# A change to a kernel

A Trainium2 kernel in raw Bass. Each change is traced through the code before it is run; then its result is given, and at the end why.

## The inputs

From the reference program:

~~~python
kernel_name = 'mk_adj_resnorm_d4_adj_r2_22e05a'
~~~

The reference program's inputs, by name, type and shape:

~~~text
x: float32 [4096, 128]
adj: float32 [4096, 4096]
L0_gnn_W_self: float32 [128, 128]
L0_gnn_W_neigh: float32 [128, 128]
L1_gnn_kernel: float32 [128, 128]
L1_gnn_bias: float32 [128]
L2_gnn_W1: float32 [128, 128]
L2_gnn_b1: float32 [128]
L2_gnn_W2: float32 [128, 128]
L2_gnn_b2: float32 [128]
L3_gnn_W: float32 [128, 128]
L3_gnn_b: float32 [128]
~~~

## The kernel

This version passes the check below. Lines that stand in the diff are not repeated here, as marked.

~~~python
import concourse.bass as bass
from concourse import mybir
from contextlib import ExitStack
def kernel_body(
    nc: bass.Bass,
    adj_tiles: bass.AP,
    x_blocks: bass.AP,
    x_t: bass.AP,
    W_self: bass.AP,
    W_neigh: bass.AP,
    L1_kernel: bass.AP,
    L1_bias: bass.AP,
    W1: bass.AP,
    b1: bass.AP,
    W2: bass.AP,
    b2: bass.AP,
    L3_W: bass.AP,
    L3_b: bass.AP,
    out: bass.AP,
):
    fp32 = mybir.dt.float32
    fp32r = mybir.dt.float32r
    ALU = mybir.AluOpType
    ACT = mybir.ActivationFunctionType
    P = 128
    D = x_t.shape[0]
    N = x_t.shape[1]
    CHUNKS, TILES = adj_tiles.shape[0], adj_tiles.shape[1]
    CW = N // CHUNKS
    BPC = CW // P
    BPT = 2
# ... lines 32 to 93 stand in the diff
            return ctx.enter_context(nc.sbuf_tensor(name, shape, dt))
        def pb(name, shape):
            return ctx.enter_context(nc.psum_tensor(name, shape, fp32))
        def sem(name):
            return ctx.enter_context(nc.semaphore(name))
# ... lines 99 to 109 stand in the diff
        w_l1 = sb("w_l1", [P, D])
        w_1 = sb("w_1", [P, D])
        w_2 = sb("w_2", [P, D])
        w_3 = sb("w_3", [P, D])
        b_l1 = sb("b_l1", [P, D])
        b_1 = sb("b_1", [P, D])
        b_2 = sb("b_2", [P, D])
        b_3 = sb("b_3", [P, D])
        ident = sb("ident", [P, P])
        ones = sb("ones", [P, 1])
        minus_half = sb("minus_half", [P, BPC])
        xt = sb("xt", [P, CW])
        t_agg = sb("t_agg", [P, 2, CW])
        t_y = sb("t_y", [P, 2, CW])
# ... lines 124 to 138 stand in the diff
                   (b_2[:], b2.rearrange("d o -> (d o)").partition_broadcast(P)),
                   (b_3[:], L3_b.partition_broadcast(P))]
        W_OF = [w_neigh, w_l1, w_1, w_2, w_3, w_3]
        B_OF = [None, b_l1, b_1, b_2, b_3, b_3]
        x_loaded = [sem(f"x_loaded{k}") for k in range(CHUNKS)]
        raw_loaded = [sem(f"raw_loaded{s}") for s in range(RAW)]
        w_loaded = sem("w_loaded")
        xt_loaded = sem("xt_loaded")
        stored = sem("stored")
        ident_zeroed = sem("ident_zeroed")
        ident_ready = sem("ident_ready")
        ones_ready = sem("ones_ready")
        half_ready = sem("half_ready")
        w_res_ready = sem("w_res_ready")
        hi_ready = sem("hi_ready")
        lo_ready = sem("lo_ready")
        f_done = sem("f_done")
        e_done = sem("e_done")
        deg_step = sem("deg_step")
# ... lines 158 to 166 stand in the diff
        res_ready = sem("res_ready")
        zb_ready = sem("zb_ready")
        silu_ready = sem("silu_ready")
        y_ready = sem("y_ready")
        stats_ready = sem("stats_ready")
        moments_ready = sem("moments_ready")
# ... lines 173 to 179 stand in the diff
        block = ctx.enter_context(nc.Block())
        def cols(t, c):
            return t[:, c * CW:(c + 1) * CW]
        def op_cols(t, p, c):
            return t[:, p % 2, c * CW:(c + 1) * CW]
        def op_block(t, p, j):
# ... lines 186 to 197 stand in the diff
            g = SPLIT_STEP[s]
            if g in EARLY_NO:
                eng.wait_ge(e_done, EARLY_NO[g] + 1)
            else:
# ... lines 202 to 242 stand in the diff
                for b in range(BPT):
                    j = k * BPC + h * BPT + b
                    a_hi = adj_hi[:, s % SPLIT, b * CW:(b + 1) * CW]
                    nc.tensor.matmul(bank, op_block(op_hi, p, j), a_hi, start=first and b == 0, stop=False)
                    nc.tensor.matmul(bank, op_block(op_lo, p, j), a_hi, start=False, stop=False)
# ... lines 248 to 426 stand in the diff
                        wait_split_used(act, s - SPLIT)
                    nc.scalar.copy(adj_hi[:, s % SPLIT, :], raw[:, g % RAW, :]).then_inc(hi_ready, 1)
            act.wait_ge(stored, 16 * CHUNKS)
        @block.vector
        def _(dve):
            def split_x(k):
# ... lines 433 to 527 stand in the diff
                        nc.vector.tensor_tensor(lo, cols(x_rows, c), hi, ALU.subtract).then_inc(op_ready, 1)
                    if p == 2:
                        nc.vector.scalar_tensor_tensor(out=lo, in0=y, scalar=0.0, in1=hi, op0=ALU.max,
                                                       op1=ALU.subtract).then_inc(op_ready, 1)
# ... lines 532 to 558 stand in the diff
            pool.wait_ge(ident_zeroed, 1)
            nc.gpsimd.affine_select(out=ident[:], in_=ident[:], compare_op=ALU.not_equal, fill=1.0, base=0,
                                    pattern=[[-1, P]], channel_multiplier=1).then_inc(ident_ready, 1)
            nc.gpsimd.memset(ones[:], 1.0).then_inc(ones_ready, 1)
# ... lines 563 to 570 stand in the diff
    import concourse.bacc as _bacc
    from concourse import mybir as _mybir
    from concourse.bass_utils import run_bass_kernel_spmd as _run
    P, CW, BPT = 128, 512, 2
    x, adj = _np.asarray(x), _np.asarray(adj)
    n, d = x.shape
    tiles = adj.T.reshape(n // (BPT * P), BPT, P, n // CW, CW).transpose(3, 0, 2, 1, 4)
    arrays = {
        "adj_tiles": tiles.reshape(n // CW, n // (BPT * P), P, BPT * CW),
        "x_blocks": x.reshape(n // P, P, d).transpose(1, 0, 2).reshape(P, n * d // P),
        "x_t": x.T,
        "W_self": L0_gnn_W_self, "W_neigh": L0_gnn_W_neigh, "L1_kernel": L1_gnn_kernel,
        "L1_bias": _np.asarray(L1_gnn_bias).reshape(d, 1), "W1": L2_gnn_W1,
        "b1": _np.asarray(L2_gnn_b1).reshape(d, 1), "W2": L2_gnn_W2, "b2": _np.asarray(L2_gnn_b2).reshape(d, 1),
        "L3_W": L3_gnn_W, "L3_b": _np.asarray(L3_gnn_b),
    }
    arrays = {name: _np.ascontiguousarray(a) for name, a in arrays.items()}
    nc = _bacc.Bacc("TRN2", target_bir_lowering=False, num_devices=1)
    args = [nc.dram_tensor(name, a.shape, _mybir.dt.from_np(a.dtype), kind="ExternalInput").ap()
            for name, a in arrays.items()]
    args.append(nc.dram_tensor("out", (n, d), _mybir.dt.float32, kind="ExternalOutput").ap())
    kernel_body(nc, *args)
    r = _run(nc, [arrays], core_ids=[0])
    return r.results[0]["out"]
~~~

## The check

Each version is built for the chip and then run in the instruction-level simulator with its race detector on. The run must end, and the outputs must be finite and agree with the reference within bounds. A version can fail by a data race, a semaphore race, a deadlock, NaN or inf, wrong values, a read of memory that it has not written, or a refusal by the build. The simulator fills memory that was never written with NaN and refuses most reads of bytes that still belong to an earlier tile.

## Change 1, to the kernel above

~~~diff
--- before.py
+++ after.py
@@ -32,62 +32,83 @@
     TW = BPT * CW
     PASSES = 6
     LAST = PASSES - 1
-    RAW = 7
-    SPLIT = 7
-    F_BANKS = 4
+    RAW = 8
+    SPLIT = 8
+    BANKS = 6
     EPS = 1e-5
     NORM = [0, 1, 3, 5]
     FIRST_ORDER = (
-        [(i, q, False) for i in range(3) for q in range(8)]
-        + [(3, 3, False), (3, 4, False), (3, 0, True), (3, 5, False), (3, 1, True), (3, 6, False), (3, 2, True),
-           (3, 7, False)]
-        + [(4, 4, False), (4, 0, True), (4, 5, False), (4, 1, True), (4, 6, False), (4, 2, True), (4, 7, False),
-           (4, 3, True)]
-        + [(5, 5, False), (5, 0, True), (5, 1, True), (5, 6, False), (5, 2, True), (5, 3, True), (5, 7, False),
-           (5, 4, True)]
-        + [(6, 6, False), (6, 0, True), (6, 1, True), (6, 2, True), (6, 7, False), (6, 3, True), (6, 4, True),
-           (6, 5, True)]
-        + [(7, 7, False)] + [(7, q, True) for q in range(7)]
+        [(0, i, q, False) for q in range(8) for i in (0, 1)]
+        + [(0, 2, q, False) for q in range(8)]
+        + [(0, 3, 3, False), (0, 3, 4, False), (0, 3, 5, False), (0, 3, 0, True), (0, 3, 6, False), (0, 3, 1, True),
+           (0, 3, 7, False), (0, 3, 2, True)]
+        + [(0, 4, 4, False), (0, 4, 0, True), (0, 4, 5, False), (0, 4, 1, True), (0, 4, 6, False), (0, 4, 2, True),
+           (0, 4, 7, False), (0, 4, 3, True)]
+        + [(0, 5, 5, False), (0, 5, 0, True), (0, 5, 1, True), (0, 5, 6, False), (0, 5, 2, True), (0, 5, 3, True),
+           (0, 5, 7, False), (0, 5, 4, True)]
+        + [(0, 6, 6, False), (0, 6, 0, True), (0, 6, 1, True), (0, 6, 2, True), (0, 6, 7, False), (0, 6, 3, True),
+           (0, 6, 4, True), (0, 6, 5, True)]
+        + [(0, 7, 7, False), (0, 7, 0, True), (0, 7, 1, True), (1, 2, 2, False), (0, 7, 2, True), (0, 7, 3, True),
+           (1, 3, 3, False), (0, 7, 4, True), (0, 7, 5, True), (1, 4, 4, False), (0, 7, 6, True)]
     )
     NEXT_ORDER = (
-        [(1, 1, False), (2, 1, False), (2, 2, False), (3, 3, False), (0, 0, False), (1, 0, False), (4, 4, False),
-         (2, 0, False), (5, 5, False), (5, 6, False)]
-        + [(3, q, True) for q in range(3)] + [(5, 7, False)]
-        + [(4, q, True) for q in range(4)] + [(6, 6, False)]
-        + [(5, q, True) for q in range(5)] + [(6, 7, False)]
-        + [(6, q, True) for q in range(6)] + [(7, 7, False)]
-        + [(7, q, True) for q in range(7)]
+        [(0, 1, 1, False), (0, 2, 1, False), (0, 5, 5, False), (0, 5, 6, False), (0, 5, 7, False)]
+        + [(0, 0, 0, False), (0, 6, 6, False), (0, 1, 0, False), (0, 6, 7, False), (0, 2, 0, False), (0, 7, 7, False)]
+        + [(0, i, q, True) for i in range(3, 7) for q in range(i)]
+        + [(0, 7, 0, True), (0, 7, 1, True), (1, 2, 2, False), (0, 7, 2, True), (0, 7, 3, True), (1, 3, 3, False),
+           (0, 7, 4, True), (0, 7, 5, True), (1, 4, 4, False), (0, 7, 6, True)]
     )
-    def order(p):
-        if p == 0:
-            return FIRST_ORDER
-        return [(i, q, e and p < LAST) for i, q, e in NEXT_ORDER]
     def chunk(p, i):
         return i if p % 2 == 0 else CHUNKS - 1 - i
-    STEPS = [(p, i, q, h, e, p == 0 and not e) for p in range(PASSES) for i, q, e in order(p) for h in range(2)]
+    STEPS = [(s + ahead, chunk(s + ahead, i), chunk(s + ahead, q), h, early and s < LAST, s == 0 and not early
+              and ahead == 0)
+             for s in range(PASSES) for ahead, i, q, early in (FIRST_ORDER if s == 0 else NEXT_ORDER)
+             if s + ahead < PASSES for h in range(2)]
     TOTAL = len(STEPS)
-    FINISHED_AT = {}
-    BEGUN_AT = {}
-    EARLY_FROM = {}
-    EARLY_TO = {}
+    BEGUN = {}
+    ENDED = {}
     SPLIT_NO = {}
     EARLY_NO = {}
-    for g, (p, i, q, h, e, whole) in enumerate(STEPS):
-        n = p * CHUNKS + i
-        FINISHED_AT[n] = g
-        BEGUN_AT.setdefault(n, g)
-        if e:
-            EARLY_TO[n] = g
-            EARLY_FROM.setdefault(n, g)
-            EARLY_NO[g] = len(EARLY_NO)
+    DEG_NO = {}
+    BANK = {}
+    BEFORE = {}
+    FINISH = []
+    last_of = {}
+    for g, (p, r, k, h, e, whole) in enumerate(STEPS):
+        last_of[p, r] = g
+    free = [(b, None) for b in range(BANKS)]
+    for g, (p, r, k, h, e, whole) in enumerate(STEPS):
+        if p == 0:
+            DEG_NO[g] = len(DEG_NO)
         if not whole:
             SPLIT_NO[g] = len(SPLIT_NO)
+        if e:
+            EARLY_NO[g] = len(EARLY_NO)
+        for key in [(p, r)] + [(p + 1, r)] * e:
+            if key not in BANK:
+                BANK[key], BEFORE[key] = free.pop(0)
+                BEGUN[key] = (g, key[0] - p)
+            if last_of[key] == g:
+                ENDED[key] = g
+                free.append((BANK[key], key))
+                FINISH.append(key)
+    FINISH_NO = {key: m for m, key in enumerate(FINISH)}
     SPLIT_STEP = list(SPLIT_NO)
-    EARLY_CHUNKS = list(EARLY_TO)
-    CHUNK_STEPS = 2 * CHUNKS
-    def has_part(n):
-        p, i = n // CHUNKS, n % CHUNKS
-        return p > 0 and (p - 1) * CHUNKS + CHUNKS - 1 - i in EARLY_TO
+    DEG_LAST = {r: [g for g in DEG_NO if STEPS[g][1] == r][-1] for r in range(CHUNKS)}
+    RESIDUAL_FROM = max(g for g in DEG_NO) + 1
+    DEG_FIRST = {r: [g for g in DEG_NO if STEPS[g][1] == r][0] for r in range(CHUNKS)}
+    DEG_ROWS_AT = 1
+    Z_AT = 3
+    SUM_AT = 8
+    RDEG_AT = 8
+    BIAS_AT = 9
+    SILU_AT = 10
+    NORM_AT = 11
+    OP_HI_AT = 12
+    OP_AT = 13
+    TAIL = 14
+    X_SPLIT_AT = 34
+    ROWS_STEP = [6, 14] + [ENDED[0, r - 1] + 11 for r in range(2, CHUNKS)]
     ctx = ExitStack()
     with ctx:
         def sb(name, shape, dt=fp32):
@@ -99,11 +120,10 @@
         op_hi = sb("op_hi", [P, 2, N], fp32r)
         op_lo = sb("op_lo", [P, 2, N], fp32r)
         x_rows = sb("x_rows", [P, N])
-        part = sb("part", [P, N])
         raw = sb("raw", [P, RAW, TW])
         adj_hi = sb("adj_hi", [P, SPLIT, TW], fp32r)
         adj_lo = sb("adj_lo", [P, SPLIT, TW], fp32r)
-        deg_part = sb("deg_part", [P, TW])
+        deg_part = sb("deg_part", [P, 2, TW])
         deg_sum = sb("deg_sum", [P, CW])
         w_res = sb("w_res", [P, D])
         w_neigh = sb("w_neigh", [P, D])
@@ -124,15 +144,13 @@
         t_x = sb("t_x", [P, CW])
         t_aux = sb("t_aux", [P, CW])
         rdeg = sb("rdeg", [P, BPC])
-        stats = sb("stats", [P, BPC, 6])
-        moments = sb("moments", [P, BPC, 2])
-        var_eps = sb("var_eps", [P, BPC])
-        rstd = sb("rstd", [P, BPC])
-        shift = sb("shift", [P, BPC])
-        f_acc = pb("f_acc", [P, F_BANKS, CW])
-        e_acc = pb("e_acc", [P, CW])
+        stats = sb("stats", [P, 2, BPC, 6])
+        moments = sb("moments", [P, 2, BPC, 2])
+        var_eps = sb("var_eps", [P, 2, BPC])
+        rstd = sb("rstd", [P, 2, BPC])
+        shift = sb("shift", [P, 2, BPC])
+        acc = pb("acc", [P, BANKS, CW])
         z_rows = pb("z_rows", [P, 2, CW])
-        p_deg = pb("p_deg", [P, CW])
         WEIGHTS = [(w_res[:], W_self), (w_neigh[:], W_neigh), (w_l1[:], L1_kernel), (w_1[:], W1), (w_2[:], W2),
                    (w_3[:], L3_W), (b_l1[:], L1_bias.rearrange("d o -> (d o)").partition_broadcast(P)),
                    (b_1[:], b1.rearrange("d o -> (d o)").partition_broadcast(P)),
@@ -158,9 +176,8 @@
         deg_ready = sem("deg_ready")
         rows_done = sem("rows_done")
         rows_out = sem("rows_out")
-        agg0_out = sem("agg0_out")
         agg_out = sem("agg_out")
-        part_out = sem("part_out")
+        deg_rows_done = sem("deg_rows_done")
         z_done = sem("z_done")
         deg_clip = sem("deg_clip")
         rdeg_ready = sem("rdeg_ready")
@@ -173,7 +190,7 @@
         var_ready = sem("var_ready")
         rstd_ready = sem("rstd_ready")
         shift_ready = sem("shift_ready")
-        norm0_ready = sem("norm0_ready")
+        edge_norm_ready = sem("edge_norm_ready")
         norm_ready = sem("norm_ready")
         op_hi_ready = sem("op_hi_ready")
         op_ready = sem("op_ready")
@@ -186,12 +203,10 @@
             return t[:, p % 2, j * P:(j + 1) * P]
         def rows4(t):
             return t.rearrange("p (b d) -> p b d", b=BPC)
-        def norm_no(n):
-            return NORM.index(n // CHUNKS) * CHUNKS + n % CHUNKS
+        def norm_no(m):
+            return NORM.index(m // CHUNKS) * CHUNKS + m % CHUNKS
         def op_no(p, k):
-            return p * CHUNKS + (k if p == 0 else chunk(p - 1, k))
-        def early_wait(n):
-            return EARLY_NO[EARLY_TO[n]] + 1
+            return k if p == 0 else CHUNKS + FINISH_NO[p - 1, k]
         def wait_raw(eng, g):
             eng.wait_ge(raw_loaded[g % RAW], 16 * (g // RAW + 1))
         def wait_split_used(eng, s):
@@ -202,41 +217,40 @@
                 eng.wait_ge(f_done, g + 1)
         @block.sync
         def _(sp):
-            for g, (p, i, q, h, e, whole) in enumerate(STEPS):
+            def load_x(k):
+                sp.dma_start(cols(x_rows, k), cols(x_blocks, k)).then_inc(x_loaded[k], 16)
+            for g, (p, r, k, h, e, whole) in enumerate(STEPS):
+                if g % 4 == 0 and g // 4 < CHUNKS:
+                    load_x(g // 4)
                 if g >= RAW:
                     before = g - RAW
                     if STEPS[before][5]:
                         sp.wait_ge(f_done, before + 1)
                     else:
                         sp.wait_ge(lo_ready, SPLIT_NO[before] + 1)
-                    if STEPS[before][0] == 0:
-                        sp.wait_ge(deg_step, before + 1)
-                sp.dma_start(raw[:, g % RAW, :], adj_tiles[chunk(p, i), 2 * chunk(p, q) + h]).then_inc(
-                    raw_loaded[g % RAW], 16)
+                    if before in DEG_NO:
+                        sp.wait_ge(deg_step, DEG_NO[before] + 1)
+                sp.dma_start(raw[:, g % RAW, :], adj_tiles[r, 2 * k + h]).then_inc(raw_loaded[g % RAW], 16)
         @block.tensor
         def _(pe):
-            def finish(g, p, i, q, h, whole):
-                n = p * CHUNKS + i
-                bank = f_acc[:, i % F_BANKS, :]
-                first = BEGUN_AT[n] == g
-                last_step = FINISHED_AT[n] == g
-                if first and n >= F_BANKS:
-                    before = n - F_BANKS
-                    if before < CHUNKS:
-                        pe.wait_ge(agg0_out, before + 1)
-                    else:
-                        pe.wait_ge(agg_out, before - CHUNKS + 1)
-                k = chunk(p, q)
-                if whole:
-                    pe.wait_ge(x_loaded[k], 16)
-                    wait_raw(pe, g)
-                    for b in range(BPT):
-                        j = k * BPC + h * BPT + b
-                        last = nc.tensor.matmul(bank, x_rows[:, j * P:(j + 1) * P],
-                                                raw[:, g % RAW, b * CW:(b + 1) * CW],
-                                                start=first and b == 0, stop=last_step and b == BPT - 1)
-                    last.then_inc(f_done, 1)
-                    return
+            def begin(key, g):
+                first = BEGUN[key][0] == g
+                if first and BEFORE[key] is not None:
+                    pe.wait_ge(agg_out, FINISH_NO[BEFORE[key]] + 1)
+                return first
+            def whole_step(g, p, r, k, h):
+                first, ends = begin((p, r), g), ENDED[p, r] == g
+                bank = acc[:, BANK[p, r], :]
+                pe.wait_ge(x_loaded[k], 16)
+                wait_raw(pe, g)
+                for b in range(BPT):
+                    j = k * BPC + h * BPT + b
+                    last = nc.tensor.matmul(bank, x_rows[:, j * P:(j + 1) * P], raw[:, g % RAW, b * CW:(b + 1) * CW],
+                                            start=first and b == 0, stop=ends and b == BPT - 1)
+                last.then_inc(f_done, 1)
+            def split_step(g, p, r, k, h, done):
+                first, ends = begin((p, r), g), ENDED[p, r] == g
+                bank = acc[:, BANK[p, r], :]
                 s = SPLIT_NO[g]
                 pe.wait_ge(op_ready, op_no(p, k) + 1)
                 pe.wait_ge(hi_ready, s + 1)
@@ -248,179 +262,143 @@
                 pe.wait_ge(lo_ready, s + 1)
                 for b in range(BPT):
                     j = k * BPC + h * BPT + b
-                    last = nc.tensor.matmul(bank, op_block(op_hi, p, j),
-                                            adj_lo[:, s % SPLIT, b * CW:(b + 1) * CW],
-                                            start=False, stop=last_step and b == BPT - 1)
-                last.then_inc(f_done, 1)
-            def early(g, p, i, q, h):
-                n = p * CHUNKS + i
-                s = SPLIT_NO[g]
-                first = EARLY_FROM[n] == g
-                if first and EARLY_CHUNKS.index(n) > 0:
-                    pe.wait_ge(part_out, EARLY_CHUNKS.index(n))
-                k = chunk(p, q)
-                pe.wait_ge(op_ready, op_no(p + 1, k) + 1)
-                for b in range(BPT):
-                    j = k * BPC + h * BPT + b
-                    a_hi = adj_hi[:, s % SPLIT, b * CW:(b + 1) * CW]
-                    a_lo = adj_lo[:, s % SPLIT, b * CW:(b + 1) * CW]
-                    nc.tensor.matmul(e_acc[:], op_block(op_hi, p + 1, j), a_hi, start=first and b == 0, stop=False)
-                    nc.tensor.matmul(e_acc[:], op_block(op_lo, p + 1, j), a_hi, start=False, stop=False)
-                    last = nc.tensor.matmul(e_acc[:], op_block(op_hi, p + 1, j), a_lo, start=False,
-                                            stop=EARLY_TO[n] == g and b == BPT - 1)
-                last.then_inc(e_done, 1)
-            def rows_of_x(c):
+                    last = nc.tensor.matmul(bank, op_block(op_hi, p, j), adj_lo[:, s % SPLIT, b * CW:(b + 1) * CW],
+                                            start=False, stop=ends and b == BPT - 1)
+                last.then_inc(done, 1)
+            def rows_of_x(m):
                 pe.wait_ge(w_res_ready, 1)
-                pe.wait_ge(xt_loaded, 16 * (c + 1))
-                if c > 0:
-                    pe.wait_ge(rows_out, c)
+                pe.wait_ge(xt_loaded, 16 * (m + 1))
+                if m > 0:
+                    pe.wait_ge(rows_out, m)
                 for b in range(BPC):
                     last = nc.tensor.matmul(z_rows[:, 1, b * D:(b + 1) * D], xt[:, b * P:(b + 1) * P], w_res[:],
                                             start=True, stop=True)
                 last.then_inc(rows_done, 1)
-            def times_weight(n):
-                p = n // CHUNKS
+            def degrees(m):
+                pe.wait_ge(deg_ready, m + 1)
+                if m > 0:
+                    pe.wait_ge(y_ready, BPC * m)
+                for b in range(BPC):
+                    last = nc.tensor.matmul(z_rows[:, 0, b:b + 1], deg_sum[:, b * P:(b + 1) * P], ones[:], start=True,
+                                            stop=True)
+                last.then_inc(deg_rows_done, 1)
+            def times_weight(m):
+                p = FINISH[m][0]
+                pe.wait_ge(agg_out, m + 1)
+                bank = z_rows[:, 0 if p == 0 else m % 2, :]
                 if p == 0:
-                    pe.wait_ge(deg_ready, n + 1)
-                    pe.wait_ge(agg0_out, n + 1)
-                    if n > 0:
-                        pe.wait_ge(y_ready, BPC * n)
-                    for b in range(BPC):
-                        nc.tensor.matmul(p_deg[:, b:b + 1], deg_sum[:, b * P:(b + 1) * P], ones[:], start=True,
-                                         stop=True)
-                    bank = z_rows[:, 0, :]
+                    pe.wait_ge(deg_clip, m + 1)
+                elif m == CHUNKS:
+                    pe.wait_ge(y_ready, BPC * CHUNKS)
+                elif m == CHUNKS + 1:
+                    pe.wait_ge(rows_out, CHUNKS)
                 else:
-                    pe.wait_ge(agg_out, n - CHUNKS + 1)
-                    if n == CHUNKS:
-                        pe.wait_ge(y_ready, BPC * CHUNKS)
-                    elif n == CHUNKS + 1:
-                        pe.wait_ge(rows_out, CHUNKS)
-                    else:
-                        pe.wait_ge(zb_ready, n - CHUNKS - 1)
-                    bank = z_rows[:, n % 2, :]
+                    pe.wait_ge(zb_ready, m - CHUNKS - 1)
                 for b in range(BPC):
-                    last = nc.tensor.matmul(bank[:, b * D:(b + 1) * D], t_agg[:, n % 2, b * P:(b + 1) * P],
+                    last = nc.tensor.matmul(bank[:, b * D:(b + 1) * D], t_agg[:, m % 2, b * P:(b + 1) * P],
                                             W_OF[p][:], start=True, stop=True)
                 last.then_inc(z_done, 1)
-            due = None
-            g = 0
-            for p in range(PASSES):
-                for v, (i, q, e) in enumerate(order(p)):
-                    for h in range(2):
-                        finish(g + h, p, i, q, h, STEPS[g + h][5])
-                    if due is not None:
-                        times_weight(due)
-                        due = None
-                    if p == 0 and v == 2:
+            for g in range(0, TOTAL + 2 * Z_AT, 2):
+                for m, key in enumerate(FINISH):
+                    if g < TOTAL + 2 and key[0] == 0 and g - ENDED[key] == DEG_ROWS_AT:
+                        degrees(m)
+                    if g - ENDED[key] == Z_AT:
+                        times_weight(m)
+                if g in ROWS_STEP:
+                    if g == ROWS_STEP[0]:
                         pe.wait_ge(ones_ready, 1)
                         pe.wait_ge(w_loaded, 16 * len(WEIGHTS))
-                    if p == 0 and v % CHUNKS == 3:
-                        rows_of_x(v // CHUNKS)
-                    if FINISHED_AT[p * CHUNKS + i] == g + 1:
-                        due = p * CHUNKS + i
-                    if e:
-                        for h in range(2):
-                            early(g + h, p, i, q, h)
-                        if due is not None:
-                            times_weight(due)
-                            due = None
-                    g += 2
-            times_weight(due)
-        AGG0_AT = 6
-        PART_AT = 6
-        OP_HI_AT = 10
-        AGG_AT = 5
-        BIAS_AT = 7
-        NORM_AT = 8
-        OP_AT = 9
-        TAIL = 12
+                    rows_of_x(ROWS_STEP.index(g))
+                if g >= TOTAL:
+                    continue
+                for v in (g, g + 1):
+                    p, r, k, h, e, whole = STEPS[v]
+                    if whole:
+                        whole_step(v, p, r, k, h)
+                    else:
+                        split_step(v, p, r, k, h, f_done)
+                if e:
+                    for v in (g, g + 1):
+                        split_step(v, p + 1, r, k, STEPS[v][3], e_done)
         @block.scalar
         def _(act):
             def split_x(k):
                 act.wait_ge(x_loaded[k], 16)
                 nc.scalar.copy(op_cols(op_hi, 0, k), cols(x_rows, k)).then_inc(op_hi_ready, 1)
-            def after(n, at):
-                p, c = n // CHUNKS, chunk(n // CHUNKS, n % CHUNKS)
-                if p == 4 and at == BIAS_AT + 1:
-                    act.wait_ge(zb_ready, n - CHUNKS + 1)
-                    if n > 4 * CHUNKS:
-                        act.wait_ge(op_ready, n + CHUNKS)
-                    nc.scalar.activation(t_x[:], t_y[:, n % 2, :], ACT.Silu).then_inc(silu_ready, 1)
-                if p == LAST and at == BIAS_AT + 1:
-                    act.wait_ge(zb_ready, n - CHUNKS + 1)
-                    if n > LAST * CHUNKS:
-                        act.wait_ge(y_ready, BPC * CHUNKS + n - 3 * CHUNKS)
-                    nc.scalar.activation(t_aux[:], t_y[:, n % 2, :], ACT.Silu).then_inc(silu_ready, 1)
-                if p == 0 and at == OP_HI_AT:
-                    act.wait_ge(shift_ready, n + 1)
-                    if n > 0:
-                        act.wait_ge(op_ready, CHUNKS + n)
+            def sum_out(m):
+                key = FINISH[m]
+                act.wait_ge(f_done, ENDED[key] + 1)
+                if m > 1:
+                    act.wait_ge(z_done, m - 1)
+                nc.scalar.copy(t_agg[:, m % 2, :], acc[:, BANK[key], :]).then_inc(agg_out, 1)
+            def self_rows(m):
+                act.wait_ge(rows_done, m + 1)
+                if m > 0:
+                    act.wait_ge(y_ready, BPC * m)
+                nc.scalar.copy(t_aux[:], z_rows[:, 1, :]).then_inc(rows_out, 1)
+                if m + 1 < CHUNKS:
+                    xt_load(m + 1)
+            def after(m, at):
+                p, c = FINISH[m]
+                if at == SUM_AT:
+                    sum_out(m)
+                if p == 0 and m > 0 and at == SUM_AT:
+                    self_rows(m)
+                if p == 4 and at == SILU_AT:
+                    act.wait_ge(zb_ready, m - CHUNKS + 1)
+                    if m > 4 * CHUNKS:
+                        act.wait_ge(op_ready, m + CHUNKS)
+                    nc.scalar.activation(t_x[:], t_y[:, m % 2, :], ACT.Silu).then_inc(silu_ready, 1)
+                if p == LAST and at == SILU_AT:
+                    act.wait_ge(zb_ready, m - CHUNKS + 1)
+                    if m > LAST * CHUNKS:
+                        act.wait_ge(y_ready, BPC * CHUNKS + m - 3 * CHUNKS)
+                    nc.scalar.activation(t_aux[:], t_y[:, m % 2, :], ACT.Silu).then_inc(silu_ready, 1)
+                if p in (0, LAST) and at == OP_HI_AT:
+                    act.wait_ge(shift_ready, norm_no(m) % (2 * CHUNKS) + 1)
+                    if p == 0 and m > 0:
+                        act.wait_ge(op_ready, CHUNKS + m)
+                    if m > LAST * CHUNKS:
+                        act.wait_ge(stored, 16 * (m - LAST * CHUNKS))
                     for b in range(BPC):
                         blk = slice(b * D, (b + 1) * D)
-                        nc.scalar.activation(t_x[:, blk], t_y[:, n % 2, blk], ACT.Identity, bias=shift[:, b:b + 1],
-                                             scale=rstd[:, b:b + 1]).then_inc(norm0_ready, 1)
+                        nc.scalar.activation(t_x[:, blk], t_y[:, m % 2, blk], ACT.Identity, bias=shift[:, m % 2, b:b + 1],
+                                             scale=rstd[:, m % 2, b:b + 1]).then_inc(edge_norm_ready, 1)
                 if p < LAST and at == OP_HI_AT:
                     dst = op_cols(op_hi, p + 1, c)
                     if p == 0:
-                        act.wait_ge(norm0_ready, BPC * (n + 1))
+                        act.wait_ge(edge_norm_ready, BPC * (m + 1))
                         nc.scalar.copy(dst, t_x[:]).then_inc(op_hi_ready, 1)
                     if p in (1, 3):
-                        act.wait_ge(norm_ready, BPC * (norm_no(n) - CHUNKS + 1))
+                        act.wait_ge(norm_ready, BPC * (m % CHUNKS + 1 + (CHUNKS if p == 3 else 0)))
                         nc.scalar.copy(dst, cols(x_rows, c)).then_inc(op_hi_ready, 1)
                     if p == 2:
-                        act.wait_ge(zb_ready, n - CHUNKS + 1)
-                        nc.scalar.activation(dst, t_y[:, n % 2, :], ACT.Relu).then_inc(op_hi_ready, 1)
+                        act.wait_ge(zb_ready, m - CHUNKS + 1)
+                        nc.scalar.activation(dst, t_y[:, m % 2, :], ACT.Relu).then_inc(op_hi_ready, 1)
                     if p == 4:
-                        act.wait_ge(silu_ready, n - 4 * CHUNKS + 1)
+                        act.wait_ge(silu_ready, m - 4 * CHUNKS + 1)
                         nc.scalar.copy(dst, t_x[:]).then_inc(op_hi_ready, 1)
                 if p == LAST and at == OP_HI_AT:
-                    act.wait_ge(norm_ready, BPC * (norm_no(n) - CHUNKS + 1))
+                    act.wait_ge(edge_norm_ready, BPC * (m - 4 * CHUNKS + 1))
                     act.dma_start(out[c * CW:(c + 1) * CW, :].rearrange("(b p) d -> p b d", p=P),
                                   rows4(t_x[:])).then_inc(stored, 16)
-            def sum_out(n):
-                act.wait_ge(f_done, FINISHED_AT[n] + 1)
-                if n > 1:
-                    act.wait_ge(z_done, n - 1)
-                nc.scalar.copy(t_agg[:, n % 2, :], f_acc[:, n % F_BANKS, :]).then_inc(agg0_out, 1)
-            def part_sum(n):
-                p, c = n // CHUNKS, chunk(n // CHUNKS, n % CHUNKS)
-                act.wait_ge(e_done, early_wait(n))
-                if has_part(n):
-                    act.wait_ge(agg_out, n - CHUNKS + 1)
-                nc.scalar.copy(cols(part, c), e_acc[:]).then_inc(part_out, 1)
-            def xt_load(c):
-                if c > 0:
-                    act.wait_ge(rows_done, c)
-                act.dma_start(xt[:], cols(x_t, c)).then_inc(xt_loaded, 16)
-            act.dma_start(cols(x_rows, 0), cols(x_blocks, 0)).then_inc(x_loaded[0], 16)
-            act.dma_start(cols(x_rows, 1), cols(x_blocks, 1)).then_inc(x_loaded[1], 16)
+            def xt_load(m):
+                if m > 0:
+                    act.wait_ge(rows_done, m)
+                act.dma_start(xt[:], cols(x_t, FINISH[m][1])).then_inc(xt_loaded, 16)
+            for dst, src in WEIGHTS[:2]:
+                act.dma_start(dst, src).then_inc(w_loaded, 16)
             xt_load(0)
-            for dst, src in WEIGHTS:
+            for dst, src in WEIGHTS[2:]:
                 act.dma_start(dst, src).then_inc(w_loaded, 16)
-            for k in range(2, CHUNKS):
-                act.dma_start(cols(x_rows, k), cols(x_blocks, k)).then_inc(x_loaded[k], 16)
             for g in range(TOTAL + TAIL):
-                for n in range(CHUNKS):
-                    if g - FINISHED_AT[n] == AGG0_AT:
-                        sum_out(n)
-                for n in range(PASSES * CHUNKS):
-                    after(n, g - FINISHED_AT[n])
-                for n in EARLY_CHUNKS:
-                    if g - EARLY_TO[n] == PART_AT:
-                        part_sum(n)
-                if g >= TOTAL:
-                    continue
-                p, i, q, h, e, whole = STEPS[g]
-                if p == 0 and i == 1 and h == 0:
-                    split_x(g // 2 - CHUNKS)
-                if p == 0 and g % CHUNK_STEPS == 10:
-                    act.wait_ge(rows_done, i + 1)
-                    if i > 0:
-                        act.wait_ge(y_ready, BPC * i)
-                    nc.scalar.copy(t_aux[:], z_rows[:, 1, :]).then_inc(rows_out, 1)
-                    if i + 1 < CHUNKS:
-                        xt_load(i + 1)
-                if not whole:
+                for m, key in enumerate(FINISH):
+                    after(m, g - ENDED[key])
+                if g == ROWS_STEP[0] + 2:
+                    self_rows(0)
+                if g % 2 == 0 and 0 <= g - X_SPLIT_AT < 2 * CHUNKS:
+                    split_x((g - X_SPLIT_AT) // 2)
+                if g in SPLIT_NO:
                     s = SPLIT_NO[g]
                     wait_raw(act, g)
                     if s >= SPLIT:
@@ -433,95 +411,84 @@
                 dve.wait_ge(op_hi_ready, k + 1)
                 nc.vector.tensor_tensor(op_cols(op_lo, 0, k), cols(x_rows, k), op_cols(op_hi, 0, k).bitcast(fp32),
                                         ALU.subtract).then_inc(op_ready, 1)
-            def degree(g, i):
+            def degree(g, r):
                 wait_raw(dve, g)
                 src = raw[:, g % RAW, :]
-                if g % CHUNK_STEPS == 0:
-                    if i > 0:
-                        dve.wait_ge(deg_ready, i)
-                    nc.vector.tensor_copy(deg_part[:], src).then_inc(deg_step, 1)
+                sums = deg_part[:, r % 2, :]
+                if g == DEG_FIRST[r]:
+                    if r > 1:
+                        dve.wait_ge(deg_ready, r - 1)
+                    nc.vector.tensor_copy(sums, src).then_inc(deg_step, 1)
                 else:
-                    dve.wait_ge(deg_step, g)
-                    nc.vector.tensor_tensor(deg_part[:], deg_part[:], src, ALU.add).then_inc(deg_step, 1)
-                if g % CHUNK_STEPS == CHUNK_STEPS - 1:
-                    dve.wait_ge(deg_step, g + 1)
-                    if i > 0:
-                        dve.wait_ge(z_done, i)
-                    nc.vector.tensor_tensor(deg_sum[:], deg_part[:, 0:CW], deg_part[:, CW:TW],
-                                            ALU.add).then_inc(deg_ready, 1)
-            def moments_of(n):
-                m = norm_no(n)
+                    dve.wait_ge(deg_step, DEG_NO[g])
+                    nc.vector.tensor_tensor(sums, sums, src, ALU.add).then_inc(deg_step, 1)
+                if g == DEG_LAST[r]:
+                    dve.wait_ge(deg_step, DEG_NO[g] + 1)
+                    if r > 0:
+                        dve.wait_ge(deg_rows_done, r)
+                    nc.vector.tensor_tensor(deg_sum[:], sums[:, 0:CW], sums[:, CW:TW], ALU.add).then_inc(deg_ready, 1)
+            def moments_of(m):
+                v = norm_no(m)
                 for b in range(BPC):
-                    nc.vector.bn_stats(stats[:, b, :], t_y[:, n % 2, b * D:(b + 1) * D]).then_inc(stats_ready, 1)
-                dve.wait_ge(stats_ready, BPC * (m + 1))
+                    nc.vector.bn_stats(stats[:, m % 2, b, :], t_y[:, m % 2, b * D:(b + 1) * D]).then_inc(stats_ready, 1)
+                dve.wait_ge(stats_ready, BPC * (v + 1))
                 for b in range(BPC):
-                    nc.vector.bn_aggr(moments[:, b, :], stats[:, b, :]).then_inc(moments_ready, 1)
-                dve.wait_ge(moments_ready, BPC * (m + 1))
-                nc.vector.tensor_scalar(var_eps[:], moments[:, :, 1], EPS, None, ALU.add).then_inc(var_ready, 1)
-            def sum_out(n):
-                p, c = n // CHUNKS, chunk(n // CHUNKS, n % CHUNKS)
-                acc = f_acc[:, n % F_BANKS, :]
-                dve.wait_ge(f_done, FINISHED_AT[n] + 1)
-                dve.wait_ge(z_done, n - 1)
-                if has_part(n):
-                    dve.wait_ge(part_out, EARLY_CHUNKS.index((p - 1) * CHUNKS + CHUNKS - 1 - n % CHUNKS) + 1)
-                    nc.vector.tensor_tensor(t_agg[:, n % 2, :], acc, cols(part, c), ALU.add).then_inc(agg_out, 1)
-                else:
-                    nc.vector.tensor_copy(t_agg[:, n % 2, :], acc).then_inc(agg_out, 1)
-            def after(n, at):
-                p, c = n // CHUNKS, chunk(n // CHUNKS, n % CHUNKS)
-                y = t_y[:, n % 2, :]
+                    nc.vector.bn_aggr(moments[:, m % 2, b, :], stats[:, m % 2, b, :]).then_inc(moments_ready, 1)
+                dve.wait_ge(moments_ready, BPC * (v + 1))
+                nc.vector.tensor_scalar(var_eps[:, m % 2, :], moments[:, m % 2, :, 1], EPS, None, ALU.add).then_inc(var_ready, 1)
+            def after(m, at):
+                p, c = FINISH[m]
+                y = t_y[:, m % 2, :]
+                if p == 0 and at == RDEG_AT:
+                    dve.wait_ge(deg_rows_done, m + 1)
+                    nc.vector.tensor_scalar(rdeg[:], z_rows[:, 0, 0:BPC], 1.0, None, ALU.max).then_inc(deg_clip, 1)
+                    dve.wait_ge(deg_clip, m + 1)
+                    nc.vector.reciprocal(rdeg[:], rdeg[:]).then_inc(rdeg_ready, 1)
                 if p == 0 and at == BIAS_AT:
-                    dve.wait_ge(z_done, n + 1)
-                    nc.vector.tensor_scalar(rdeg[:], p_deg[:, 0:BPC], 1.0, None, ALU.max).then_inc(deg_clip, 1)
-                    dve.wait_ge(deg_clip, n + 1)
-                    nc.vector.reciprocal(rdeg[:], rdeg[:]).then_inc(rdeg_ready, 1)
-                    dve.wait_ge(rdeg_ready, n + 1)
-                    dve.wait_ge(rows_out, n + 1)
+                    dve.wait_ge(rdeg_ready, m + 1)
+                    if m > 1:
+                        dve.wait_ge(edge_norm_ready, BPC * (m - 1))
+                    dve.wait_ge(z_done, m + 1)
+                    dve.wait_ge(rows_out, m + 1)
                     for b in range(BPC):
                         blk = slice(b * D, (b + 1) * D)
                         nc.vector.scalar_tensor_tensor(out=y[:, blk], in0=z_rows[:, 0, blk], scalar=rdeg[:, b:b + 1],
                                                        in1=t_aux[:, blk], op0=ALU.mult,
                                                        op1=ALU.add).then_inc(y_ready, 1)
-                    dve.wait_ge(y_ready, BPC * (n + 1))
-                    moments_of(n)
+                    dve.wait_ge(y_ready, BPC * (m + 1))
+                    moments_of(m)
                 if p > 0 and at == BIAS_AT:
-                    if p == 1:
-                        nc.vector.tensor_tensor(cols(x_rows, c), op_cols(op_hi, 1, c).bitcast(fp32),
-                                                op_cols(op_lo, 1, c).bitcast(fp32), ALU.add).then_inc(res_ready, 1)
-                    dve.wait_ge(z_done, n + 1)
-                    nc.vector.tensor_tensor(rows4(y), rows4(z_rows[:, n % 2, :]),
+                    dve.wait_ge(z_done, m + 1)
+                    if m > LAST * CHUNKS + 1:
+                        dve.wait_ge(edge_norm_ready, BPC * (m - 4 * CHUNKS - 1))
+                    nc.vector.tensor_tensor(rows4(y), rows4(z_rows[:, m % 2, :]),
                                             B_OF[p][:].unsqueeze(1).broadcast_to([P, BPC, D]),
                                             ALU.add).then_inc(zb_ready, 1)
                 if p in (1, 3) and at == BIAS_AT:
-                    dve.wait_ge(zb_ready, n - CHUNKS + 1)
+                    dve.wait_ge(zb_ready, m - CHUNKS + 1)
                     if p == 1:
-                        dve.wait_ge(res_ready, n - CHUNKS + 1)
+                        dve.wait_ge(res_ready, m - CHUNKS + 1)
                     nc.vector.scalar_tensor_tensor(out=y, in0=y, scalar=0.0, in1=cols(x_rows, c), op0=ALU.max,
                                                    op1=ALU.add).then_inc(y_ready, 1)
-                    dve.wait_ge(y_ready, BPC * CHUNKS + norm_no(n) - CHUNKS + 1)
-                    moments_of(n)
-                if p == LAST and at == BIAS_AT + 1:
-                    dve.wait_ge(silu_ready, n - 4 * CHUNKS + 1)
+                    dve.wait_ge(y_ready, BPC * CHUNKS + norm_no(m) - CHUNKS + 1)
+                    moments_of(m)
+                if p == LAST and at == SILU_AT:
+                    dve.wait_ge(silu_ready, m - 4 * CHUNKS + 1)
                     nc.vector.tensor_tensor(y, t_aux[:], cols(x_rows, c), ALU.add).then_inc(y_ready, 1)
-                    dve.wait_ge(y_ready, BPC * CHUNKS + norm_no(n) - CHUNKS + 1)
-                    moments_of(n)
-                if p == 0 and at == NORM_AT:
-                    dve.wait_ge(rstd_ready, norm_no(n) + 1)
-                    nc.vector.scalar_tensor_tensor(out=shift[:], in0=moments[:, :, 0], scalar=-1.0, in1=rstd[:],
+                    dve.wait_ge(y_ready, BPC * CHUNKS + norm_no(m) - CHUNKS + 1)
+                    moments_of(m)
+                if p in (0, LAST) and at == NORM_AT:
+                    dve.wait_ge(rstd_ready, norm_no(m) + 1)
+                    nc.vector.scalar_tensor_tensor(out=shift[:, m % 2, :], in0=moments[:, m % 2, :, 0], scalar=-1.0, in1=rstd[:, m % 2, :],
                                                    op0=ALU.mult, op1=ALU.mult).then_inc(shift_ready, 1)
-                norm_at = NORM_AT + 1 if p == LAST else NORM_AT
-                if p in (1, 3, LAST) and at == norm_at:
-                    dve.wait_ge(rstd_ready, norm_no(n) + 1)
-                    if p == LAST and n > LAST * CHUNKS:
-                        dve.wait_ge(stored, 16 * (n - LAST * CHUNKS))
+                if p in (1, 3) and at == NORM_AT:
+                    dve.wait_ge(rstd_ready, norm_no(m) + 1)
                     for b in range(BPC):
-                        blk = slice(b * D, (b + 1) * D)
-                        dst = t_x[:, blk] if p == LAST else x_rows[:, c * CW + b * D:c * CW + (b + 1) * D]
-                        nc.vector.tensor_scalar(dst, y[:, blk], moments[:, b, 0:1], rstd[:, b:b + 1], ALU.subtract,
-                                                ALU.mult).then_inc(norm_ready, 1)
+                        nc.vector.tensor_scalar(x_rows[:, c * CW + b * D:c * CW + (b + 1) * D],
+                                                y[:, b * D:(b + 1) * D], moments[:, m % 2, b, 0:1], rstd[:, m % 2, b:b + 1],
+                                                ALU.subtract, ALU.mult).then_inc(norm_ready, 1)
                 if p < LAST and at == OP_AT:
-                    dve.wait_ge(op_hi_ready, n + CHUNKS + 1)
+                    dve.wait_ge(op_hi_ready, m + CHUNKS + 1)
                     hi = op_cols(op_hi, p + 1, c).bitcast(fp32)
                     lo = op_cols(op_lo, p + 1, c)
                     if p in (1, 3):
@@ -532,27 +499,21 @@
                     if p in (0, 4):
                         nc.vector.tensor_tensor(lo, t_x[:], hi, ALU.subtract).then_inc(op_ready, 1)
             for g in range(TOTAL + TAIL):
-                for n in range(CHUNKS, PASSES * CHUNKS):
-                    if g - FINISHED_AT[n] == AGG_AT:
-                        sum_out(n)
-                for n in range(PASSES * CHUNKS):
-                    after(n, g - FINISHED_AT[n])
-                if g >= TOTAL:
-                    continue
-                p, i, q, h, e, whole = STEPS[g]
+                for m, key in enumerate(FINISH):
+                    after(m, g - ENDED[key])
                 if g == 4:
                     dve.wait_ge(ident_ready, 1)
                     dve.wait_ge(w_loaded, 16 * len(WEIGHTS))
                     nc.vector.tensor_tensor(w_res[:], w_res[:], ident[:], ALU.add).then_inc(w_res_ready, 1)
-                if p == 0 and i == 1 and h == 0:
-                    split_x(g // 2 - CHUNKS)
-                if not whole:
+                if g % 2 == 0 and 0 <= g - X_SPLIT_AT < 2 * CHUNKS:
+                    split_x((g - X_SPLIT_AT) // 2)
+                if g in SPLIT_NO:
                     s = SPLIT_NO[g]
                     dve.wait_ge(hi_ready, s + 1)
                     nc.vector.tensor_tensor(adj_lo[:, s % SPLIT, :], raw[:, g % RAW, :],
                                             adj_hi[:, s % SPLIT, :].bitcast(fp32), ALU.subtract).then_inc(lo_ready, 1)
-                if p == 0:
-                    degree(g, i)
+                if g in DEG_NO:
+                    degree(g, STEPS[g][1])
         @block.gpsimd
         def _(pool):
             nc.gpsimd.memset(ident[:], 0.0).then_inc(ident_zeroed, 1)
@@ -563,8 +524,15 @@
             nc.gpsimd.memset(minus_half[:], -0.5).then_inc(half_ready, 1)
             pool.wait_ge(half_ready, 1)
             for m in range(len(NORM) * CHUNKS):
+                if CHUNKS <= m < 2 * CHUNKS:
+                    c = FINISH[m][1]
+                    if m == CHUNKS:
+                        pool.wait_ge(f_done, RESIDUAL_FROM)
+                        pool.wait_ge(op_ready, 2 * CHUNKS)
+                    nc.gpsimd.tensor_tensor(cols(x_rows, c), op_cols(op_hi, 1, c).bitcast(fp32),
+                                            op_cols(op_lo, 1, c).bitcast(fp32), ALU.add).then_inc(res_ready, 1)
                 pool.wait_ge(var_ready, m + 1)
-                nc.gpsimd.tensor_tensor(rstd[:], var_eps[:], minus_half[:], ALU.pow).then_inc(rstd_ready, 1)
+                nc.gpsimd.tensor_tensor(rstd[:, m % 2, :], var_eps[:, m % 2, :], minus_half[:], ALU.pow).then_inc(rstd_ready, 1)
 def kernel(x, adj, L0_gnn_W_self, L0_gnn_W_neigh, L1_gnn_kernel, L1_gnn_bias, L2_gnn_W1, L2_gnn_b1, L2_gnn_W2,
            L2_gnn_b2, L3_gnn_W, L3_gnn_b):
     import numpy as _np
~~~

### Trace

1. Hunks in order.
- Header: RAW and SPLIT go from 7 to 8; F_BANKS becomes BANKS = 6; new FIRST_ORDER and NEXT_ORDER with an `ahead` field; BANK, BEFORE, FINISH and ENDED are computed; new lag constants, X_SPLIT_AT = 34 and ROWS_STEP.
- Buffers: `part` removed; raw, adj_hi and adj_lo grow; deg_part, stats, moments, var_eps, rstd and shift are doubled; `acc` replaces f_acc and e_acc; p_deg goes.
- Semaphores: agg0_out and part_out removed, deg_rows_done added, norm0_ready becomes edge_norm_ready.
- Helpers: op_no now goes by FINISH_NO.
- sync: x loads move here; the degree wait goes through DEG_NO.
- tensor: whole_step, split_step, degrees into z_rows bank 0, times_weight at lag 3.
- scalar: sum_out for every pass at lag 8, self_rows, the last-pass norm, and split_x at g = 34, 36, ... 48.
- vector: RDEG at 8, BIAS at 9, NORM at 11, OP at 13, and split_x at the same g.
- gpsimd: residual sum for pass 1; rstd in two slots.

2. Space. CHUNKS is 8 by the order lists, so N = 4096.
- op_hi and op_lo take 65536 bytes, x_rows 16384, raw, adj_hi and adj_lo 98304, deg_part 8192, deg_sum 2048.
- Weights and biases take 5120, ident 512, xt 2048, t_agg and t_y 8192, t_x and t_aux 4096.
- That is 210432, plus about 400 bytes of small tensors, against the Trainium skill's usable space of about 208 KiB. It fits.
- PSUM: 6 banks of acc plus 2 of z_rows is exactly 8.

3. When do the rows of pass 0 end? The list opens with `for q in range(8) for i in (0, 1)`, two steps per entry. Row 0 has its last entry at index 14, so ENDED[0,0] = 29. Row 1 has index 15, so ENDED[0,1] = 31. Row 2 ends with entry 23, so 47. FINISH begins (0,0), (0,1), (0,2). Rows 0 and 1 therefore run their lagged work only two steps apart.

4. Early steps on sync. x chunk k is loaded at g = 4k, thus by g = 28, each with its own semaphore. Raw slot reuse at g waits f_done and deg_step of g - 8. For g = 36 that is step 28, which the tensor queue has issued before g = 30. No cycle there.

5. The tensor queue around row 0's end.
- At g = 30 degrees(0) waits `deg_ready` 1, from vector g = 29.
- At g = 32 times_weight(0) waits agg_out 1 (scalar g = 37) and deg_clip 1 (vector g = 37). Vector needs raw up to step 36 for that, whose predecessor 28 is finished.
- degrees(1), also at g = 32, waits y_ready 4, from vector g = 38. Vector's prior step 37 reuses the slot of step 29, also finished.
- At g = 34 times_weight(1) waits for scalar and vector at g = 39; raw 38 follows step 30, done.
So these lags hold. Bank 0 of z_rows is also ordered: deg_clip precedes the product's write, and y_ready precedes the next degrees.

6. xt and bank 1. rows_of_x(0) is at g = 6 and self_rows(0) at scalar g = 8; rows_of_x(1) at g = 14 waits rows_out 1. self_rows(1) at scalar g = 39 waits y_ready 4, from vector g = 38. Vector at 38 needs z_done 1 and rows_out 1, both available. That chain closes.

7. Now op_hi_ready, which two kinds of scalar copies increment: `split_x` and the OP_HI_AT copies. Vector waits by `op_hi_ready, k + 1` in split_x and by `op_hi_ready, m + CHUNKS + 1` at OP_AT. The latter assumes all eight x splits come before the first OP_HI_AT copy. Do they? Scalar's splits are at g = 34 + 2k: k = 0..7 at 34, 36, 38, 40, 42, 44, 46, 48. OP_HI_AT = 12 puts m = 0 at g = 41 and m = 1 at g = 43, in the middle of the splits.

8. Scalar by hand.
- g = 34, 36, 38, 40: splits 0 to 3, count 4.
- g = 41: m = 0 waits `shift_ready` 1, given by vector at NORM_AT, g = 40. Four Identity activations, then the copy: count 5.
- g = 42: split 4: count 6.
- g = 43: m = 1 waits `shift_ready, norm_no(m) % (2 * CHUNKS) + 1` = 2, then `op_ready, CHUNKS + m` = 9.

9. Vector by hand.
- g = 40: NORM for m = 0 (40 - 29 = 11), shift_ready 1; BIAS for m = 1 (40 - 31 = 9); then split 3, op_ready 4.
- g = 42: `after` runs for m in FINISH order before split_x. m = 0 has at = 13 = OP_AT, so it waits op_hi_ready 0 + 8 + 1 = 9. Only after that does m = 1, at = 11 = NORM_AT, issue its shift.

10. Is there a way out? Vector at g = 42 needs count 9 while scalar has given 6. The seventh increment stands at scalar g = 43, behind shift_ready 2. That comes from m = 1's NORM, which stands behind vector's own wait at g = 42. Each queue issues its waits in order, so neither moves. The printed code shows no other increment of op_hi_ready or shift_ready. The omitted lines lie inside the op_hi copy and op_lo branches and do not lie on this cycle.
Even with that cycle set aside, scalar's op_ready 9 wait needs eight x splits plus m = 0's op_lo, while vector's later splits also sit behind g = 42.

11. A side effect in the same place: vector's split_x(4) waits op_hi_ready 5, which m = 0's copy at g = 41 meets in place of split 4. Vector never reaches it, as its g = 42 wait comes first.

12. Remaining places. The pool's residual sum waits RESIDUAL_FROM and 16 op_ready, much later than the stop. rstd, shift and moments in two slots for m = 0 and 1 do not overlap. The last-pass changes are never reached.

13. Weighing: the cycle between scalar g = 43 and vector g = 42 does not depend on timing and is met before pass 0 ends. No earlier unordered access was found. The forecast is a hang.

Verdict before the run: it deadlocks (chance of passing: 4 in 100).

### Result

The version deadlocked.

~~~text
DeadlockException: Deadlock detected!
simulate(): machine quiescent with 14 timeline(s) still parked — deadlock:
  Core 0: DVE waits for ACT, ACT waits for DVE.
  Core 0: DVE is stuck at I-10122 (TensorTensor, kernel.py:500): op_hi_ready (Sem148) is 6 and must be >= 9. ACT I-8224 (TensorCopy, kernel.py:371) would add 1, but comes 5 instructions after I-8218, where ACT is stuck; 41 more instructions would add to it.
  Core 0: ACT is stuck at I-8218 (EventSemaphore, just before kernel.py:365): shift_ready (Sem145) is 1 and must be >= 2. DVE I-10124 (Tensor
~~~

## Trying a fix

Steps 7 to 10 found this fault. DVE's 9 is the m = 0 wait `op_hi_ready, m + CHUNKS + 1`; the 6 is splits 0 to 4 plus m = 0's copy. ACT's shift_ready 1 below 2 is m = 1's wait; the message is cut inside I-10124. Eight x splits must precede m = 0's copy.

~~~diff
--- before.py
+++ after.py
@@ -108,5 +108,5 @@
     OP_AT = 13
     TAIL = 14
-    X_SPLIT_AT = 34
+    X_SPLIT_AT = 26
     ROWS_STEP = [6, 14] + [ENDED[0, r - 1] + 11 for r in range(2, CHUNKS)]
     ctx = ExitStack()
~~~

Splits now stand at g = 26 to 40, before scalar's copy at g = 41, so op_hi_ready and op_ready count x chunks first. Chunk 7 is loaded at sync g = 28 and split at g = 40. Scalar at 40 depends on vector only through 38, so the new places close no cycle. Space is unchanged. Later passes, never reached so far, carry the remaining risk; their row ends at least four steps apart suit the printed lags. Chance of passing: 84 in 100.

The patched version passed the check.

The run confirms that the earlier start clears the deadlock and that the later passes finish in the simulator; the patched version was not run on a chip. It cures the fault by placement, adds no wait and gives up no part of the change.

The cause's "Eight x splits must precede m = 0's copy" is too strict: vector's wait for 9 holds if they stand before scalar's m = 1 `shift_ready` wait at g = 43.

## Why change 1 failed

The deciding rule is that each queue meets its waits in order, as the message shows: the missing increment stands behind the instruction at which ACT is stuck.

Before the change, row 0's copy also stood among the x splits, but rows 0 and 1 ended at 15 and 31. The splits ran at 16 to 30, so scalar could supply every increment of vector's total before row 1's shift wait at 41.

The Trainium skill's page on debugging hangs names unsatisfiable semaphore waits as a cause, so a chip would hang too (not run).

The trace in hindsight. Steps 7 to 10 decided it.

False: step 10, "The omitted lines lie inside the op_hi copy and op_lo branches". No line of those branches is left out: the diff and the kernel listing together print them whole, so the cycle rests on printed code alone. Step 7 also overstates: the wait for 9 does not assume that all eight splits come before the first `OP_HI_AT` copy, only that they come before row 1's. The old kernel issued row 0's copy at g = 25, ahead of its last three splits, and passed.

Step 11's borrowed count is a fact of the failing version's queue order. In the patched version the last split stands at g = 40, so row 0's copy at g = 41 cannot stand in for one. The passing run leaves no hang in the lag chains of steps 5 and 6.

To carry over. When a change moves work on a queue that feeds a counting semaphore, list that queue's increments and waits in issue order and check that every increment a total counts on stands ahead of any wait that needs the waiter's later work.
